# A change to a kernel

A Trainium2 kernel in Tile. Each change is traced through the code before it is run; then its result is given, and at the end why.

## The inputs

The reference program's inputs, by name, type and shape:

~~~text
L0_attn_x: float32 [8, 512, 128]
L0_attn_w_qkv: float32 [384, 128]
L0_attn_w_out: float32 [128, 128]
L0_ffn_w1_w: float32 [512, 128]
L0_ffn_w1_s: float32 [512]
L0_ffn_w2_w: float32 [512, 128]
L0_ffn_w2_s: float32 [512]
L0_ffn_h1_w: float32 [512, 512]
L0_ffn_h1_s: float32 [512]
L0_ffn_h2_w: float32 [512, 512]
L0_ffn_h2_s: float32 [512]
L0_ffn_w3_w: float32 [128, 512]
L0_ffn_w3_s: float32 [128]
L1_attn_Wq: float32 [128, 1024]
L1_attn_Wk: float32 [128, 1024]
L1_attn_Wv: float32 [128, 1024]
L1_attn_W_pre_th: float32 [16, 16]
L1_attn_W_post_th: float32 [16, 16]
L1_attn_mem_k: float32 [16, 4, 64]
L1_attn_mem_v: float32 [16, 4, 64]
L1_attn_head_scale_params: float32 [1, 16, 1, 1]
L1_attn_Wg: float32 [128, 1024]
L1_attn_bg: float32 [1024]
L1_attn_Wo: float32 [1024, 128]
L1_ffn_gate_w: float32 [16, 128]
L1_ffn_w1: float32 [16, 64, 128]
L1_ffn_w3: float32 [16, 64, 128]
L1_ffn_w2: float32 [16, 128, 64]
L1_ffn_sw1: float32 [64, 128]
L1_ffn_sw3: float32 [64, 128]
L1_ffn_sw2: float32 [128, 64]
~~~

## The kernel

This version passes the check below. Parts that the changes do not touch are left out, as marked.

~~~python
import math
from contextlib import ExitStack
import concourse.bass as bass
import concourse.tile as tile
from concourse import mybir
from concourse.bass import ds, ts
from concourse._compat import with_exitstack
F32 = mybir.dt.float32
F32R = mybir.dt.float32r
BF16 = mybir.dt.bfloat16
AF = mybir.ActivationFunctionType
ALU = mybir.AluOpType
AX = mybir.AxisListType
PSUM = bass.MemoryType.PSUM
P = 128
B, S, D = 8, 512, 128
NT = S // P
# ... lines 18 to 24 left out
H1, DH = 16, 64
NC = H1 * DH // P
NMEM = 4
TOPK = 64
QK_SCALE = 10.0
GI = P // H1
NG = P // GI
NE, EH = 16, 64
NEC = NE * EH // P
# ... lines 34 to 41 left out
    def pool(self, ctx, name, bufs=1, side="left", space=None):
# ... lines 43 to 61 left out
        for lo in range(0, n, 512):
# ... lines 63 to 70 left out
        for src, at in self.pieces(stage, name, shape):
# ... lines 72 to 74 left out
        hi = pool.tile(shape, F32R, tag=f"{name}_hi", name=f"{name}_hi")
        lo = pool.tile(shape, F32R, tag=f"{name}_lo", name=f"{name}_lo")
        for src, at in self.pieces(stage, name, shape):
# ... lines 78 to 92 left out
        hi = sb.tile([P, S], F32R, tag="xT_hi", name=f"xTh{name}")
        lo = sb.tile([P, S], F32R, tag="xT_lo", name=f"xTl{name}")
# ... lines 95 to 99 left out
        st = pool.tile([P, NT, 6], F32, tag="ln_st", name=f"ln_st{name}", bufs=2)
# ... lines 101 to 112 left out
class Rotary(Phase):
    def run(self, ctx, xa, then):
        tc, nc = self.tc, self.nc
        V, A, G = nc.vector, nc.scalar, nc.gpsimd
        wp = self.pool(ctx, "a0w")
        sb = self.pool(ctx, "a0", 2)
        ps = self.pool(ctx, "a0p", 2, space=PSUM)
# ... lines 120 to 173 left out
                    hi = sb.tile([P, S], F32R, tag="hi", name=f"{what}h{b}", bufs=1)
                    lo = sb.tile([P, S], F32R, tag="lo", name=f"{what}l{b}", bufs=1)
# ... lines 176 to 203 left out
        def maxima(b, m, r, a0):
# ... lines 205 to 208 left out
            if (r, a0) == (0, 0):
                live[b, m, "nm"] = sb.tile([P, NT, 4], F32, tag="nm", name=f"nm{b}_{m}")
            nm = live[b, m, "nm"]
# ... lines 212 to 234 left out
        def weights(b, h):
# ... lines 236 to 239 left out
            for tiles in ((0,), (1,), (2, 3)):
                p = ps.tile([P, S], F32, tag="st", name=f"st{b}_{h}_{tiles[0]}", bufs=3)
                lo = first[tiles[0]]
                hi = lo
                for t in tiles:
                    at, n = first[t] - lo, S - t * P
# ... lines 246 to 268 left out
        def divide(b, r):
# ... lines 270 to 275 left out
            rec = sb.tile([P, H0], F32, tag="rec", name=f"rec{b}_{r}")
# ... lines 277 to 333 left out
class FeedForward(Phase):
# ... lines 335 to 339 left out
        self.s3 = self.load(wp, "s3", [P, 1])
# ... lines 341 to 346 left out
    def run(self, ctx, side, xa, xs, then):
        nc = self.nc
        V, A, G = nc.vector, nc.scalar, nc.gpsimd
        sb = self.pool(ctx, "ff", 1, side)
        ps = self.pool(ctx, "ffp", 6, space=PSUM)
        ident, unroot, sc, s3 = self.ident, self.unroot, self.sc, self.s3
# ... lines 353 to 356 left out
        def halves(u, tag, name, hi=None):
# ... lines 358 to 384 left out
        def hidden(layer):
            def run(b):
                x, h = live[b]
                out = []
                for c in range(NHC):
# ... lines 390 to 399 left out
                    A.activation(u, p, AF.Gelu, scale=sc[:, 2 + layer, c : c + 1])
# ... lines 401 to 403 left out
        def output(b):
            x, h = live.pop(b)
# ... lines 406 to 409 left out
            A.mul(yT, p, s3)
# ... lines 411 to 417 left out
class Talking(Phase):
    def __init__(self, tc, a, ident, dram, xs, xo, flag):
# ... lines 420 to 425 left out
        self.v = each("tv", [P, NT, H1 * DH])
        self.vlast = each("tvl", [NMEM, H1 * DH])
        self.g = each("tg", [S, H1 * DH])
    def project_weights(self, ctx, side, stage):
        wp = self.pool(ctx, "tpw", side=side)
        self.w = [self.split(wp, stage, n, [P, H1 * DH]) for n in ("wq", "wvv", "wk", "wg")]
        self.gbias = self.load(wp, "bgrow", [P, H1 * DH])
        self.memk = self.load(wp, "memk", [NC * NMEM, 2, DH])
    def project(self, ctx, side):
        tc, nc = self.tc, self.nc
        sb = self.pool(ctx, "tp", 2, side)
        ps = self.pool(ctx, "tpp", 2, space=PSUM)
# ... lines 438 to 443 left out
        def norms(sq, parts, n, name):
            rn = sb.tile([P, n], F32, tag=f"rn{n}", name=f"rn{name}", bufs=3)[:parts]
            nc.vector.tensor_reduce(rn, sq, AX.X, ALU.add)
            nc.scalar.activation(rn, rn, AF.Sqrt)
            nc.vector.tensor_scalar_max(rn, rn, 1e-12)
            nc.vector.reciprocal(rn, rn)
            return rn.unsqueeze(2).to_broadcast([parts, n, DH])
# ... lines 451 to 460 left out
        nc.scalar.copy(memkT, pm)
        for t in xT:
            nc.vector.memset(t[:, :, :NMEM].bitcast(F32), 0.0)
        def fetch(b):
# ... lines 465 to 471 left out
            nc.scalar.copy(hi, flat)
            nc.vector.tensor_tensor(lo, flat, hi, ALU.subtract)
        def rows(b, lo, n, w, name):
            p = ps.tile([P, H1 * DH], F32, tag="mm", name=name, bufs=3)
            for half in range(2):
                self.product(
                    p[:n, ts(half, 512)],
                    [t[:, b, lo : lo + n] for t in xT],
                    [t[:, ts(half, 512)] for t in w],
                )
            return p
        def finish(b, t, what, u):
            n = f"{what}{b}_{t}"
            to = sb.tile([P, NC, P], F32, tag=f"{what}T", name=f"tp{n}")
            for half in range(2):
                pt = ps.tile([P, 4, P], F32, tag="t", name=f"pt{n}_{half}")
                for c in range(4):
                    nc.tensor.transpose(pt[:, c, :], u[:, ts(4 * half + c, P)], ident)
                if what == "k":
                    nc.scalar.copy(to[:, ts(half, 4), :], pt)
                else:
                    nc.scalar.copy(
                        to[:, ts(half, 4), :].rearrange("p k (a m c) -> p (k a) c m", a=4, c=4),
# ... lines 495 to 504 left out
        for b in range(B):
            if b + 1 < B:
                fetch(b + 1)
            for t in range(NT):
                for what, w in (("q", wq), ("v", wv), ("k", wk)):
                    n = f"{what}{b}_{t}"
                    if what == "v":
                        v = sb.tile([P, H1 * DH], F32, tag="v", name=f"tpv{b}_{t}")
                        p = rows(b, t * P, P, wv, f"p{n}")
                        nc.scalar.copy(v, p)
# ... lines 515 to 520 left out
                    p = rows(b, NMEM + t * P, P, w, f"p{n}")
                    sq = sb.tile([P, H1 * DH], F32, tag="sq", name=f"sq{n}")
                    nc.scalar.activation(sq, p, AF.Square)
                    rn = norms(sq.rearrange("p (h d) -> p h d", d=DH), P, H1, n)
                    u = sb.tile([P, H1, DH], F32, tag="u", name=f"u{n}", bufs=3)
                    nc.vector.tensor_mul(u, p.rearrange("p (h d) -> p h d", d=DH), rn)
                    wait.append((b, t, what, u.rearrange("p h d -> p (h d)")))
                    if len(wait) > 1:
                        finish(*wait.pop(0))
            v = sb.tile([NMEM, H1 * DH], F32, tag="vl", name=f"tpvl{b}", bufs=1)
            p = rows(b, S, NMEM, wv, f"pvl{b}")
            nc.vector.tensor_copy(v, p[:NMEM])
            nc.sync.dma_start(self.vlast[b], v)
        while wait:
            finish(*wait.pop(0))
        for b in range(B):
            for t in range(NT):
                p = rows(b, NMEM + t * P, P, wg, f"pg{b}_{t}")
                g = sb.tile([P, H1 * DH], F32, tag="g", name=f"tpg{b}_{t}", bufs=4)
# ... lines 540 to 542 left out
    def attend_weights(self, ctx, side):
# ... lines 544 to 547 left out
        postmix = self.load(wp, "postmix", [P, P])
        guess = self.load(wp, "guess", [P, 4, NT * NG])
        places = self.load(wp, "places", [P, WIN + 1])
        wo = self.load(wp, "wo", [P, NC, D])
        hscale = self.load(wp, "hscale", [P, NC])
        nc.vector.tensor_mul(wo, wo, hscale.unsqueeze(2).to_broadcast([P, NC, D]))
        last = wp.tile([NMEM, H1, NG // 4, GI], F32, tag="last", name="last")
        nc.vector.memset(last, 0.0)
        index = wp.tile([P, B * NT * NG], F32, tag="index", name="index")
        narrow = []
        for n, shape in (("rowof", [GI, P]), ("ahead", [GI, GI])):
            t = wp.tile(shape, BF16, tag=n, name=n)
            stage = index[:GI, : shape[1]]
# ... lines 561 to 563 left out
        nc.gpsimd.memset(index, 0.0)
        q = wp.tile([P, NC, 2, P], F32, tag="q", name="q")
        nc.gpsimd.memset(q, 0.0)
        roots = [self.constant(wp, "root", 0.5), self.constant(wp, "unroot", -0.5)]
        self.mixes = premix, postmix, guess, places, wo, last, narrow, q, index, roots
    def attend(self, ctx, side, then):
        tc, nc = self.tc, self.nc
        V, A, G = nc.vector, nc.scalar, nc.gpsimd
        premix, postmix, guess, places, wo, last, narrow, q, index, roots = self.mixes
        ident = self.ident
        (rowof, ahead), (root, unroot) = narrow, roots
        sb = self.pool(ctx, "ta", 1, side)
# ... lines 576 to 582 stand in the diff
        def width(r, i):
            return NMEM + r * P + GI * (i + 1)
        def parts(w):
            return [(0, w)] if w <= 512 else [(0, w // 2), (w // 2, w)]
        def side(r):
            return ("s", NMEM + 2 * P) if r < 2 else ("l", W)
        def needs(r, i):
            return r or i >= NG // 2
        def fetch_keys(b):
            keys[b] = kT = sb.tile([P, NC, W], F32, tag="kT", name=f"kT{b}")
            nc.sync.dma_start(kT, self.k[b])
        def fetch_values(b):
            v = sb.tile([P, NT, H1 * DH], F32, tag="v", name=f"v{b}")
            nc.sync.dma_start(v, self.v[b])
            vl = sb.tile([NMEM, H1 * DH], F32, tag="vl", name=f"vl{b}")
# ... lines 598 to 603 left out
        def products(b, r, h):
            if h == 0:
                tag, w = side(r)
                tiles[b, r, "d"] = sb.tile([P, H1, w], F32, tag=f"d{tag}", name=f"d{b}_{r}")
            d, kT = tiles[b, r, "d"], keys[b]
            for lo, hi in parts(NMEM + (r + 1) * P):
# ... lines 610 to 617 left out
                A.copy(d[:, h, lo:hi], p[:, : hi - lo])
        def turn(b, r, i):
            d = tiles[b, r, "d"]
            w = width(r, i)
            dg = sb.tile([P, W], F32, tag="dg", name=f"dg{b}_{r}_{i}", bufs=4)
            p0 = 32 * (i // 4) + i % 4
            nc.sync.dma_start(dg[:, :w], d[p0 : p0 + 4 * (GI - 1) + 1 : 4, :, :w])
            turned[b, r, i] = dg
        def block(g):
            n = f"_{g // BL}"
            st = {"x": [], "n": n}
# ... lines 629 to 635 stand in the diff
            b, r, i = seq[g]
            st, j = state[g // BL], g % BL
            dg = turned.pop((b, r, i))
            w = width(r, i)
            x = sb.tile([P, W], F32, tag="x", name=f"x{b}_{r}_{i}", bufs=NX)
            for k, (lo, hi) in enumerate(parts(w)):
                p = ps.tile([P, 512], F32, tag="px", name=f"px{b}_{r}_{i}_{lo}")
                n = hi - lo
                nc.tensor.matmul(p[:, :n], premix, dg[:, lo:hi], start=True, stop=(hi < w))
                if hi == w:
                    nc.tensor.matmul(p[:, n - GI : n], rowof, ahead, start=False, stop=True)
                to = st["mx"][:, j : j + 1]
                if k:
                    to = sm.tile([P, 1], F32, tag="mx1", name=f"mx1{b}_{r}_{i}")
                V.tensor_scalar(
                    x[:, lo:hi], p[:, :n], 1.0, None, ALU.mult, ALU.max, accum_out=to
                )
                if k:
                    m = st["mx"][:, j : j + 1]
                    V.tensor_tensor(m, m, to, ALU.max)
            if needs(r, i):
                bn = sm.tile([P, 6], F32, tag="bn", name=f"bn{b}_{r}_{i}", bufs=4)
                V.bn_stats(bn, x[:, : w - GI : BN])
                V.bn_aggr(st["mv"][:, j, :], bn)
            st["x"].append(x)
        def count(k, j, bias, to):
            b, r, i = seq[k * BL + j]
            w = width(r, i)
            dump = sb.tile([P, W], BF16, tag="dump", name=f"du{k}_{j}")
            x = state[k]["x"][j]
            A.activation(
                dump[:, :w], x[:, :w], AF.Sign, bias=bias[:, j : j + 1], accum_out=to[:, j : j + 1]
            )
        def search(k, j):
            b, r, i0 = seq[k * BL]
# ... lines 671 to 677 stand in the diff
            cols = slice(r * NG + i0, r * NG + i0 + BL)
            nz, gs, cw = (guess[:, k, cols] for k in range(3))
            if j == 0:
                sd, a1, nt, gap = (small(n) for n in ("sd", "a1", "nt", "gap"))
                V.tensor_scalar(sd, st["mv"][:, :, 1], 0.0, None, ALU.max)
                G.tensor_tensor(sd, sd, root.to_broadcast([P, BL]), ALU.pow)
                G.tensor_tensor(a1, sd, nz, ALU.mult)
                G.tensor_tensor(nt, a1, st["mv"][:, :, 0], ALU.subtract)
                G.tensor_tensor(gap, sd, gs, ALU.mult)
                st.update(nt=nt, gap=gap, s1=small("s1"), s2=small("s2"))
                for jj in range(BL):
                    count(k, jj, st["nt"], st["s1"])
            if j == 1:
                dd, u1, nt2 = small("dd", 2, BL), small("u1"), small("nt2")
                G.tensor_tensor(dd[:, 0], st["s1"], cw, ALU.add)
                G.tensor_tensor(u1, dd[:, 0], st["gap"], ALU.mult)
                G.tensor_tensor(nt2, st["nt"], u1, ALU.subtract)
                st.update(dd=dd, nt2=nt2)
                for jj in range(BL):
# ... lines 697 to 713 stand in the diff
            small = st["small"]
# ... lines 715 to 753 stand in the diff
                at.unsqueeze(2).to_broadcast([P, BL, WIN + 1]),
                places.unsqueeze(1).to_broadcast([P, BL, WIN + 1]),
# ... lines 756 to 812 stand in the diff
                        h = 4 * a + c
                        nc.tensor.matmul(
                            p[ts(a, 32), c, :],
                            at[:, t, h, :, :].rearrange("p j m -> p (j m)"),
                            v[:, t, ts(h, DH)],
                            start=(t == 0),
                            stop=(t == r and not spill),
                        )
                if spill:
                    for a in range(4):
                        h = 4 * a + c
                        nc.tensor.matmul(
                            p[ts(a, 32), c, :],
                            last[:, h, :, :].rearrange("p j m -> p (j m)"),
                            v[:NMEM, r + 1, ts(h, DH)] if r + 1 < NT else vl[:, ts(h, DH)],
# ... lines 828 to 836 stand in the diff
                tiles[b, r, "o"] = sb.tile([P, 2, 4, P], F32, tag="o", name=f"o{b}_{r}")
            A.copy(
                tiles[b, r, "o"][:, :, :, ts(blk, 32)],
                p.rearrange("p c (a n) -> p c a n", a=4),
            )
            if spill:
                finish(b, r)
        def finish(b, r):
            o = tiles.pop((b, r, "o"))
            y = ps.tile([P, D], F32, tag="av", name=f"y{b}_{r}")
            for c in range(NC):
                nc.tensor.matmul(y, o[:, c % 2, c // 2, :], wo[:, c, :], start=(c == 0), stop=(c == NC - 1))
            x = sm.tile([P, D], F32, tag="res", name=f"res{b}_{r}", bufs=2)
            nc.sync.dma_start(x, self.xs[b][:, r, :])
            V.tensor_add(x, x, y)
            st = sm.tile([P, 6], F32, tag="lnst", name=f"lnst{b}_{r}")
            mv = sm.tile([P, 2], F32, tag="lnmv", name=f"lnmv{b}_{r}")
            V.bn_stats(st, x)
            V.bn_aggr(mv, st)
            V.tensor_scalar(mv[:, 1:2], mv[:, 1:2], EPS, None, ALU.add)
            G.tensor_tensor(mv[:, 1:2], mv[:, 1:2], unroot, ALU.pow)
            V.tensor_scalar(x, x, mv[:, 0:1], mv[:, 1:2], ALU.subtract, ALU.mult)
# ... lines 859 to 861 left out
        for h in range(H1):
            products(*order[0], h)
        fetch_rows(*order[1])
        for g in range(LEAD):
            turn(*seq[g])
        fetch_values(0)
        nblocks = len(seq) // BL
        for g in range(len(seq) + AT[-1] + BL):
            T, i = g // NG, g % NG
            if g < len(seq):
                if g % BL == 0:
                    block(g)
                if g + LEAD < len(seq):
                    turn(*seq[g + LEAD])
                mix(g)
            for at, stage in zip(AT, (search, choose, weigh)):
                k, j = (g - at) // BL, (g - at) % BL
                if 0 <= k < nblocks:
# ... lines 880 to 886 stand in the diff
                if i < H1 // 2:
                    products(*order[T + 1], 2 * i)
                    products(*order[T + 1], 2 * i + 1)
                elif i == H1 // 2 and T + 2 < len(order):
                    if order[T + 2][0] != order[T + 1][0]:
                        fetch_keys(order[T + 2][0])
                    ins = fetch_rows(*order[T + 2])
                    if T + 3 == len(order):
                        with tc.issue_after(ins.ins):
                            then(lambda n: sb.tile([P, W], F32, tag="y", name=n, bufs=3))
        far = sm.tile([P, 1], F32, tag="far", name="far", bufs=1)
        V.tensor_mul(index, index, index)
        V.tensor_reduce(far, index, AX.X, ALU.max)
        p = ps.tile([1, P], F32, tag="av", name="pfar")
        nc.tensor.transpose(p, far, ident)
        most = sm.tile([1, 1], F32, tag="most", name="most", bufs=1)
        V.tensor_reduce(most, p, AX.X, ALU.max)
# ... lines 904 to 910 stand in the diff
    def weights(self, stage):
        nc, wp = self.nc, self.wp
        self.identr = wp.tile([P, P], F32R, tag="identr", name="identr")
        nc.vector.tensor_copy(self.identr, self.ident)
        self.unroot = self.constant(wp, "unroot", -0.5)
        self.gw = self.load(wp, "gate", [P, NE])
        self.e1, self.e3 = (self.split(wp, stage, n, [P, NE * EH]) for n in ("e1", "e3"))
        self.s1, self.s3 = (self.split(wp, stage, n, [P, EH]) for n in ("s1", "s3e"))
    def run(self, ctx, side, xo, out):
        nc = self.nc
        V, A, G = nc.vector, nc.scalar, nc.gpsimd
        sb = self.pool(ctx, "ex", 2, side)
        ps = self.pool(ctx, "exp", 2, space=PSUM)
        ident, identr, unroot, gw = self.ident, self.identr, self.unroot, self.gw
        e1, e3, s1, s3 = self.e1, self.e3, self.s1, self.s3
# ... lines 926 to 932 left out
        for k in range(2):
            t = sb.tile([P, NT, 2, 32], F32R, tag=f"comb{k}", name=f"comb{k}", bufs=1)
            G.memset(t.bitcast(F32), 0.0)
            combs.append(t)
        live = {}
        def halves(u, parts, name):
# ... lines 939 to 941 left out
            G.tensor_tensor(lo, u, hi, ALU.subtract)
            return hi, lo
        def route(b):
# ... lines 945 to 951 left out
            A.copy(xT, pT)
# ... lines 953 to 955 left out
            G.tensor_tensor(lo, xT, hi, ALU.subtract)
# ... lines 957 to 960 left out
            nm = sb.tile([P, NT], F32, tag="nm", name=f"nm{b}")
            V.tensor_reduce(nm, p, AX.X, ALU.max, negate=True)
            e = sb.tile([P, NT, NE], F32, tag="e", name=f"e{b}")
            V.tensor_tensor(e, p, nm.unsqueeze(2).to_broadcast([P, NT, NE]), ALU.add)
            A.activation(e, e, AF.Exp)
# ... lines 966 to 968 left out
            total = sb.tile([P, NT], F32, tag="total", name=f"total{b}")
            V.tensor_reduce(total, e, AX.X, ALU.add)
            V.reciprocal(total, total)
            V.tensor_mul(pr[:, :, :NE], e, total.unsqueeze(2).to_broadcast([P, NT, NE]))
            yield
            best = sb.tile([P, NT, 8], F32, tag="best", name=f"best{b}")
            rest = sb.tile([P, NT, NE + 4], F32, tag="rest", name=f"rest{b}")
            for t in range(NT):
                V.max(best[:, t, :], pr[:, t, :])
            V.memset(best[:, :, 4:], -1.0)
            yield
            for t in range(NT):
                V.match_replace(rest[:, t, :], best[:, t, :], pr[:, t, :], -2.0)
            chosen = sb.tile([P, NT, NE], F32, tag="chosen", name=f"chosen{b}")
            V.scalar_tensor_tensor(
                chosen, rest[:, :, :NE], -1.5, pr[:, :, :NE], ALU.is_lt, ALU.mult
# ... lines 985 to 987 left out
            V.tensor_reduce(four, chosen, AX.X, ALU.add)
            V.reciprocal(four, four)
            V.tensor_mul(chosen, chosen, four.unsqueeze(2).to_broadcast([P, NT, NE]))
            comb = combs[b % 2]
            V.tensor_copy(comb[:, :, 0, :NE], chosen)
            V.tensor_tensor(comb[:, :, 1, :NE], chosen, comb[:, :, 0, :NE], ALU.subtract)
# ... lines 994 to 1000 left out
            A.copy(cT, pc)
            live[b] = x, (hi, lo), cT
            yield
        def act(b, c):
            _, xT, cT = live[b]
            n = P if c < NEC else EH
            w1, w3 = (e1, e3) if c < NEC else (s1, s3)
            at = ts(c, P) if c < NEC else slice(0, EH)
            p1 = ps.tile([P, S], F32, tag="mm", name=f"pe1_{b}_{c}", bufs=5)[:n]
            self.product(p1, [w[:, at] for w in w1], xT)
            p3 = ps.tile([P, S], F32, tag="mm", name=f"pe3_{b}_{c}", bufs=5)[:n]
            self.product(p3, [w[:, at] for w in w3], xT)
            u = sb.tile([P, S], F32, tag="u", name=f"u{b}_{c}", bufs=4)[:n]
            A.activation(u, p1, AF.Silu)
# ... lines 1015 to 1020 left out
        def output(b, c):
            a = live.pop((b, c))
# ... lines 1023 to 1027 left out
        def finish(b):
            yT = sb.tile([P, S], F32, tag="yT", name=f"yT{b}")
            A.copy(yT, live.pop((b, "y")))
# ... lines 1031 to 1033 left out
            x = live.pop(b)[0]
# ... lines 1035 to 1037 left out
        for _ in route(0):
            pass
        late = []
        for b in range(B):
            way = route(b + 1) if b + 1 < B else iter(())
            for c in range(NEC + 1):
                act(b, c)
                late.append((b, c))
                if len(late) > 2:
                    output(*late.pop(0))
# ... lines 1048 to 1053 left out
class AnyTalking:
# ... lines 1055 to 1066 left out
    def layernorm(self, pool, b):
        nc, x = self.nc, self.x
        st = pool.tile([P, NT, 6], F32, tag="ln_st", name=f"ln_st{b}", bufs=2)
# ... lines 1070 to 1075 left out
        nc.scalar.activation(rs, mv[:, :, 1], AF.Sqrt, bias=self.eps)
        nc.vector.reciprocal(rs, rs)
        for t in range(NT):
            nc.vector.tensor_scalar(
# ... lines 1080 to 1083 left out
                ALU.subtract,
                ALU.mult,
# ... lines 1086 to 1089 left out
        ps = psum.tile([P, 512], F32, tag=tag, name=f"xTp{b}_{tiles[0]}")
# ... lines 1091 to 1095 left out
    def run(self, ctx):
        tc, nc = self.tc, self.nc
        wp = ctx.enter_context(tc.tile_pool(name="a1w", bufs=1))
        sb = ctx.enter_context(tc.tile_pool(name="a1", bufs=2))
        ps = ctx.enter_context(tc.tile_pool(name="a1p", bufs=2, space=PSUM))
# ... lines 1101 to 1131 left out
        def prepare(b, t):
# ... lines 1133 to 1140 left out
            for what, w in (("q", wq), ("k", wk)):
                n = sb.tile([P, H1, DH], F32, tag=what, name=f"{what}{b}_{t}", bufs=1)
                for half in range(2):
                    p = ps.tile([P, 512], F32, tag="mm", name=f"p{what}{b}_{t}_{half}")
                    nc.tensor.matmul(p, xT, w[:, ts(half, 512)], start=True, stop=True)
                    nc.scalar.copy(
                        n[:, ts(half, 8), :], p.rearrange("p (h d) -> p h d", d=DH)
                    )
                normalized(sb, n, P, H1, f"{what}{b}_{t}")
                flat = n.rearrange("p h d -> p (h d)")
                for half in range(2):
                    p = ps.tile([P, 4, P], F32, tag="mm", name=f"p{what}T{b}_{t}_{half}")
                    for c in range(4):
                        nc.tensor.transpose(
                            p[:, c, :], flat[:, ts(4 * half + c, P)], self.ident
                        )
                    if what == "q":
                        nc.scalar.copy(qT[:, ts(half, 4), :], p)
                    else:
                        nc.scalar.copy(kT[:, ts(half, 4), NMEM + t * P : NMEM + (t + 1) * P], p)
            for half in range(2):
                p = ps.tile([P, 512], F32, tag="mm", name=f"pv{b}_{t}_{half}")
                nc.tensor.matmul(p, xT, wv[:, ts(half, 512)], start=True, stop=True)
                nc.scalar.copy(v[:, t, ts(half, 512)], p)
            g = sb.tile([P, NC, P], F32, tag="g", name=f"g{b}_{t}", bufs=2)
            for half in range(2):
                p = ps.tile([P, 4, P], F32, tag="mm", name=f"pg{b}_{t}_{half}")
                for c in range(4):
                    nc.tensor.matmul(
                        p[:, c, :], wg[:, ts(4 * half + c, P)], xT, start=True, stop=True
                    )
                for c in range(4):
                    cc = 4 * half + c
                    nc.scalar.activation(
                        g[:, cc, :], p[:, c, :], AF.Sigmoid, bias=gbias[:, cc : cc + 1]
                    )
            nc.gpsimd.tensor_mul(g, g, hscale.unsqueeze(2).to_broadcast([P, NC, P]))
            ready[b, t] = qT, g
        def dots(it):
# ... lines 1180 to 1185 left out
            qs = sb.tile([P, NC, GI, H1], F32, tag="qs", name=f"qs{b}_{r}_{i}", bufs=3)
            nc.gpsimd.tensor_mul(
                qs,
                qT[:, :, ts(i, GI)].unsqueeze(3).to_broadcast([P, NC, GI, H1]),
                pre.unsqueeze(2).to_broadcast([P, NC, GI, H1]),
# ... lines 1191 to 1204 left out
            nc.scalar.copy(x[:, :w], p[:, :w])
            diag = x[:, w - P : w]
            nc.gpsimd.tensor_add(diag, diag, later[:, ds(P - GI - GI * i, P)])
            live[it] = x
        def choose(it):
            b, r, i = it
            n = f"{b}_{r}_{i}"
            x = live.pop(it)
            w = NMEM + (r + 1) * P
            best = sb.tile([P, TOPK], F32, tag="best", name=f"best{n}")
            left = sb.tile([P, NMEM + S], F32, tag="left", name=f"left{n}", bufs=1)
            src = x
            for k in range(TOPK // 8):
                nc.vector.max(best[:, ts(k, 8)], src[:, :w])
                if k == 0:
                    nm = sb.tile([P, 1], F32, tag="nmax", name=f"nmax{n}")
                    nc.scalar.mul(nm, best[:, 0:1], -1.0)
                    e = sb.tile([P, NMEM + S], F32, tag="e", name=f"e{n}", bufs=1)
                    nc.scalar.activation(e[:, :w], x[:, :w], AF.Exp, bias=nm)
                if k < TOPK // 8 - 1:
                    nc.vector.match_replace(left[:, :w], best[:, ts(k, 8)], src[:, :w], -FMAX)
                    src = left
            em = sb.tile([P, NMEM + S], F32, tag="em", name=f"em{n}", bufs=3)
            total = sb.tile([P, 1], F32, tag="total", name=f"total{n}")
            nc.vector.scalar_tensor_tensor(
                em[:, :w],
                x[:, :w],
                best[:, TOPK - 1 : TOPK],
                e[:, :w],
                ALU.is_ge,
                ALU.mult,
                accum_out=total,
            )
            rec = sb.tile([P, 1], F32, tag="rtotal", name=f"rtotal{n}")
            nc.vector.reciprocal(rec, total)
            pn = sb.tile([P, P], F32, tag="pn", name=f"pn{n}", bufs=3)
            nc.scalar.activation(pn, post, AF.Copy, scale=rec)
            live[it] = em, pn
        def mix(it):
            b, r, i = it
            n = f"{b}_{r}_{i}"
            em, pn = live.pop(it)
            if i == 0:
                at = sb.tile([P, NG, NT, P], F32, tag="at", name=f"at{b}_{r}", bufs=1)
                atm = sb.tile([NMEM, NG, P], F32, tag="atm", name=f"atm{b}_{r}", bufs=1)
                live[b, r] = at, atm
            at, atm = live[b, r]
            p = ps.tile([P, NT, P], F32, tag="p", name=f"pp{n}")
            for t in range(r + 1):
                nc.tensor.matmul(
                    p[:, t, :], em[:, NMEM + t * P : NMEM + (t + 1) * P], pn, start=True, stop=True
                )
            nc.scalar.copy(at[:, i, : r + 1, :], p[:, : r + 1, :])
            if i % 4 == 0:
                live["m"] = ps.tile([NMEM, 4, P], F32, tag="mm", name=f"pm{n}")
            nc.tensor.matmul(live["m"][:, i % 4, :], em[:, :NMEM], pn, start=True, stop=True)
            if i % 4 == 3:
                nc.scalar.copy(atm[:, i - 3 : i + 1, :], live.pop("m"))
            if i == NG - 1:
# ... lines 1264 to 1269 left out
        def finish(b, r):
            at, atm = live.pop((b, r))
            _, g = ready.pop((b, r))
            v = keys[b][1]
            og = sb.tile([P, NC, P], F32, tag="tmp", name=f"og{b}_{r}", bufs=1)
            for half in range(2):
                p = ps.tile([P, 4, P], F32, tag="mm", name=f"po{b}_{r}_{half}")
                for c in range(4):
                    for j in range(2):
                        h = 2 * (4 * half + c) + j
                        o = p[ts(j, DH), c, :].rearrange("p (g i) -> p g i", i=GI)
                        for t in range(r + 1):
                            nc.tensor.matmul(
                                o, v[:, t, ts(h, DH)], at[:, :, t, ts(h, GI)], start=(t == 0), stop=False
                            )
                        nc.tensor.matmul(
                            o, memv[:, ts(h, DH)], atm[:, :, ts(h, GI)], start=False, stop=True
                        )
                nc.vector.tensor_mul(og[:, ts(half, 4), :], p, g[:, ts(half, 4), :])
            y = ps.tile([P, D], F32, tag="mm", name=f"y{b}_{r}")
            for c in range(NC):
                nc.tensor.matmul(
                    y, og[:, c, :], wo[:, c, :], start=(c == 0), stop=(c == NC - 1)
# ... lines 1293 to 1297 left out
        pipelined(
            [(b, r, i) for b in range(B) for r in range(NT) for i in range(NG)],
            [dots, choose, mix],
        )
WIN = 16
def norm_isf(p):
    lo, hi = -9.0, 9.0
    for _ in range(80):
# ... lines 1306 to 1311 left out
def guesses():
    import numpy as np
    aim = TOPK - WIN // 2
    out = np.zeros((P, 4, NT * NG), np.float32)
    for r in range(NT):
        for i in range(NG):
            w = NMEM + r * P + GI * (i + 1)
            for m in range(GI):
                n = w - GI + m + 1
                z = norm_isf(min(aim / n, 0.97))
                pdf = math.exp(-z * z / 2) / math.sqrt(2 * math.pi)
                rows = slice(m * H1, (m + 1) * H1)
                out[rows, :, r * NG + i] = (
# ... lines 1325 to 1331 stand in the diff
def two_layers(ctx: ExitStack, tc: tile.TileContext, a, out):
    nc = tc.nc
    dram = ctx.enter_context(tc.tile_pool(name="dram", bufs=1, space=bass.MemoryType.DRAM))
    xa, xs, xo = (
        [dram.tile([P, NT, D], F32, tag=f"{n}{b}", name=f"{n}{b}") for b in range(B)]
        for n in ("xa", "xs", "xo")
    )
    keep = ctx.enter_context(tc.tile_pool(name="two", bufs=1))
    flag = keep.tile([1, 1], mybir.dt.int32, tag="flag", name="flag")
# ... lines 1341 to 1377 left out
def laid_out(i):
# ... lines 1379 to 1381 left out
    def rows(w, n):
        return w.reshape(n, w.shape[0] // n, -1).transpose(1, 0, 2)
    x = i["L0_attn_x"].reshape(B * S, D)
    t["x"] = rows(x, B * NT)
# ... lines 1386 to 1397 left out
    for h in range(H0):
        for d in range(HD0):
            for what, part, at in ((0, 0, (0, 1)), (0, 1, (2,)), (1, 0, (0, 2)), (1, 1, (1,))):
                for n in at:
# ... lines 1402 to 1410 left out
    scale = f(1.0 / math.sqrt(HD0))
    for n, s in ((0, scale), (2, f(1.0))):
# ... lines 1413 to 1415 left out
    row, col = np.arange(P)[:, None], np.arange(P)[None, :]
    t["causal"] = np.where(col > row, f(-1e30), f(0.0)).astype(f)
    t["w1"], t["w2"] = i["L0_ffn_w1_w"].T, i["L0_ffn_w2_w"].T
    for n in ("h1", "h2", "w3"):
        w = rows(i[f"L0_ffn_{n}_w"].T, NHC)
# ... lines 1421 to 1425 left out
    t["s3"] = i["L0_ffn_w3_s"][:, None]
    for to, n in (("wq", "Wq"), ("wk", "Wk"), ("wvv", "Wv"), ("wg", "Wg")):
        t[to] = i[f"L1_attn_{n}"]
    t["wo"] = rows(i["L1_attn_Wo"], NC)
    t["bg"] = i["L1_attn_bg"].reshape(NC, P).T
    t["hscale"] = np.repeat(i["L1_attn_head_scale_params"].reshape(NC, 2).T, DH, 0)
    t["pre"] = np.repeat(i["L1_attn_W_pre_th"].T.reshape(NC, 2, H1).transpose(1, 0, 2), DH, 0)
    post = np.zeros((GI, H1, H1, GI), f)
    for n in range(GI):
        post[n, :, :, n] = i["L1_attn_W_post_th"].T
    t["post"] = post.reshape(P, P)
    off = np.arange(2 * P - GI)[None, :] - (P - GI)
    t["later"] = np.where(off > row // H1, f(-FMAX), f(0.0)).astype(f)
    t["memv"] = i["L1_attn_mem_v"].transpose(1, 0, 2).reshape(NMEM, H1 * DH)
    mk = i["L1_attn_mem_k"].reshape(NC, 2, NMEM, DH)
    t["memk"] = mk.transpose(0, 2, 1, 3).reshape(NC * NMEM, 2, DH)
    for to, n in (("premix", "pre"), ("postmix", "post")):
        mix = np.zeros((GI, H1, GI, H1) if to == "premix" else (GI, H1, H1, GI), f)
        for m in range(GI):
# ... lines 1445 to 1449 left out
    t["rowof"] = np.repeat(np.eye(GI, dtype=f), H1, 1)
    t["ahead"] = np.where(np.arange(GI)[None, :] > np.arange(GI)[:, None], f(-1e30), f(0.0))
    t["guess"] = guesses()
    t["places"] = np.repeat((np.arange(17, dtype=f) - 8)[None, :], P, 0)
# ... lines 1454 to 1457 left out
    t["e2"] = rows(i["L1_ffn_w2"].transpose(0, 2, 1).reshape(NE * EH, D), NEC)
# ... lines 1459 to 1480 left out
~~~

## The check

Each version is built for the chip and then run in the instruction-level simulator with its race detector on. The run must end, and the outputs must be finite and agree with the reference within bounds. A version can fail by a data race, a semaphore race, a deadlock, NaN or inf, wrong values, a read of memory that it has not written, or a refusal by the build. The simulator fills memory that was never written with NaN and refuses most reads of bytes that still belong to an earlier tile. Tile gives a tile its slot at its first write; tiles of one tag take their slots in the order in which the code first writes them, while other ready work may be reordered; a deadlock over slots is found when the kernel is built.

## Change 1, to the kernel above

~~~diff
--- before.py
+++ after.py
@@ -576,7 +576,7 @@
         sm = self.pool(ctx, "tas", 3, side)
         ps = self.pool(ctx, "tap", 2, space=PSUM)
         W = NMEM + S
-        BL = 4
+        BL, CB = 8, 4
         order = [(b, r) for b in range(B) for r in (0, 3, 1, 2)]
         seq = [(b, r, i) for b, r in order for i in range(NG)]
         keys, values, tiles, turned, state = {}, {}, {}, {}, {}
@@ -629,7 +629,7 @@
             def small(tag, *shape):
                 return sm.tile([P, *(shape or [BL])], F32, tag=tag, name=f"{tag}{n}")
             st["small"] = small
-            st["mx"] = sm.tile([P, BL], F32, tag="mx", name=f"mx{n}", bufs=5)
+            st["mx"] = sm.tile([P, BL], F32, tag="mx", name=f"mx{n}")
             st["mv"] = small("mv", BL, 2)
             state[g // BL] = st
         def mix(g):
@@ -671,7 +671,7 @@
             st = state[k]
             small = st["small"]
             if j == 0:
-                st["nm"] = sm.tile([P, BL], F32, tag="nm", name=f"nm{k}")
+                st["nm"] = small("nm")
                 G.tensor_scalar(st["nm"], st["mx"], -1.0, 0.0, ALU.mult, ALU.add)
             if not needs(r, i0):
                 return
@@ -697,17 +697,18 @@
                     count(k, jj, st["nt2"], st["s2"])
             if j == 2:
                 dd, ab = st["dd"], small("ab", 2, BL)
-                d2, f, u2, t3 = small("d2"), small("f"), small("u2"), small("t3")
+                d2, f, u2, t3, dm = (small(n) for n in ("d2", "f", "u2", "t3", "dm"))
                 G.tensor_tensor(d2, st["s2"], cw, ALU.add)
                 G.tensor_tensor(dd[:, 1], dd[:, 0], d2, ALU.subtract)
                 V.scalar_tensor_tensor(ab, dd, -1.0, dd, ALU.mult, ALU.max)
                 V.tensor_scalar(ab, ab, 2.0, None, ALU.add)
                 V.reciprocal(f, ab[:, 1])
-                V.tensor_tensor(f, f, ab[:, 0], ALU.mult)
+                G.tensor_tensor(f, f, ab[:, 0], ALU.mult)
                 V.scalar_tensor_tensor(u2, f, 0.75, d2, ALU.min, ALU.mult)
-                V.tensor_tensor(u2, u2, st["gap"], ALU.mult)
-                V.tensor_tensor(t3, st["nt2"], u2, ALU.subtract)
-                st["nt3"] = t3
+                G.tensor_tensor(u2, u2, st["gap"], ALU.mult)
+                G.tensor_tensor(t3, u2, st["nt2"], ALU.subtract)
+                G.tensor_tensor(dm, t3, st["mx"], ALU.subtract)
+                st.update(t3=t3, dm=dm)
         def choose(k, j):
             b, r, i0 = seq[k * BL]
             st = state[k]
@@ -715,39 +716,52 @@
             i = i0 + j
             w = width(r, i)
             x = st["x"][j][:, :w]
+            if j == 0:
+                st["total"], st["vk"] = small("total"), small("vk")
+            bias = st["nm"][:, j : j + 1]
             if not needs(r, i0):
-                if i == NG // 2 - 1:
-                    y = sb.tile([P, W], F32, tag="y", name=f"y{k}", bufs=3)[:, :w]
-                    V.tensor_scalar(y, x, -1.0, None, ALU.mult)
-                    best = sm.tile([P, 8], F32, tag="low", name=f"low{k}")
-                    V.max(best, y)
-                    st["vk"] = vk = small("vk")
-                    V.tensor_scalar(
-                        vk[:, j : j + 1], best[:, w - TOPK : w - TOPK + 1], -1.0, None, ALU.mult
-                    )
+                if i < NG // 2 - 1:
+                    A.activation(x, x, AF.Exp, bias=bias, accum_out=st["total"][:, j : j + 1])
+                    return
+                A.activation(x, x, AF.Exp, bias=bias)
+                y = sb.tile([P, W], F32, tag="y", name=f"y{k}", bufs=3)[:, :w]
+                V.tensor_scalar(y, x, -1.0, None, ALU.mult)
+                best = sm.tile([P, 8], F32, tag="low", name=f"low{k}", bufs=1)
+                V.max(best, y)
+                V.tensor_scalar(
+                    st["vk"][:, j : j + 1],
+                    best[:, w - TOPK : w - TOPK + 1],
+                    -1.0,
+                    None,
+                    ALU.mult,
+                )
                 return
             if j == 0:
                 st["best"], st["s3"] = small("best", BL, WIN + 1), small("s3")
-                G.tensor_scalar(st["best"][:, :, 0], st["nt3"], -1.0, 0.0, ALU.mult, ALU.add)
+                A.activation(st["best"][:, :, 0], st["dm"], AF.Exp)
             best, s3 = st["best"], st["s3"]
             y = sb.tile([P, W], F32, tag="y", name=f"y{k}_{j}", bufs=3)[:, :w]
             A.activation(
-                y, x, AF.Sign, bias=st["nt3"][:, j : j + 1], accum_out=s3[:, j : j + 1]
+                y,
+                x,
+                AF.Sign,
+                scale=-1.0,
+                bias=st["t3"][:, j : j + 1],
+                accum_out=s3[:, j : j + 1],
             )
-            G.tensor_scalar(y, y, 1.0, -(2.0**99), ALU.add, ALU.mult)
-            G.tensor_tensor(y, y, x, ALU.add)
+            A.activation(x, x, AF.Exp, bias=bias)
+            G.tensor_tensor(y, y, x, ALU.mult)
             V.max(best[:, j, 1:9], y)
-            V.match_replace(y, best[:, j, 1:9], y, -(2.0**100))
+            V.match_replace(y, best[:, j, 1:9], y, -2.0)
             V.max(best[:, j, 9:17], y)
             if j < BL - 1:
                 return
             at = index[:, ts(k, BL)]
             V.scalar_tensor_tensor(
-                at, s3, -0.5, guess[:, 3, r * NG + i0 : r * NG + i0 + BL], ALU.mult, ALU.add
+                at, s3, 0.5, guess[:, 3, r * NG + i0 : r * NG + i0 + BL], ALU.mult, ALU.add
             )
-            tie = small("tie")
-            V.tensor_tensor(tie, best[:, :, 0], best[:, :, 1], ALU.is_equal)
-            V.scalar_tensor_tensor(at, tie, 100.0, at, ALU.mult, ALU.add)
+            V.tensor_scalar(at, at, 1.5 * 2.0**23, None, ALU.add)
+            V.tensor_scalar(at, at, 1.5 * 2.0**23, None, ALU.subtract)
             one = small("one", BL, WIN + 1)
             V.tensor_tensor(
                 one,
@@ -756,57 +770,66 @@
                 ALU.is_equal,
             )
             G.tensor_tensor(one, one, best, ALU.mult)
-            st["vk"] = vk = small("vk")
-            V.tensor_reduce(vk, one, AX.X, ALU.add)
-            V.tensor_tensor(vk, vk, st["mx"], ALU.min)
+            V.tensor_reduce(st["vk"], one, AX.X, ALU.add)
         def weigh(k, j):
             b, r, i = seq[k * BL + j]
             st = state[k]
             n = f"{b}_{r}_{i}"
-            w = width(r, i)
             end = (r + 1) * P
-            if j == 0:
-                st["at"] = sb.tile([P, NT, H1, BL, GI], F32, tag="at", name=f"at{k}", bufs=2)
+            if j % 2 == 0:
+                total = st["total"]
+                for jj in (j, j + 1):
+                    if r or i + jj - j >= NG // 2 - 1:
+                        w = width(r, i + jj - j)
+                        e = st["x"][jj][:, :w]
+                        V.scalar_tensor_tensor(
+                            e,
+                            e,
+                            st["vk"][:, jj : jj + 1],
+                            e,
+                            ALU.is_ge,
+                            ALU.mult,
+                            accum_out=total[:, jj : jj + 1],
+                        )
+                V.reciprocal(total[:, j : j + 2], total[:, j : j + 2])
+            if j % CB == 0:
+                st["at"] = sb.tile([P, NT, H1, CB, GI], F32, tag="at", name=f"at{k}_{j}", bufs=2)
             at = st["at"]
-            x = st["x"][j][:, :w]
-            total = sm.tile([P, 1], F32, tag="total", name=f"total{n}", bufs=4)
-            bias = st["nm"][:, j : j + 1]
-            if r or i >= NG // 2 - 1:
-                e = sb.tile([P, W], F32, tag="e", name=f"e{n}", bufs=2)[:, :w]
-                A.activation(e, x, AF.Exp, bias=bias)
-                vk = st["vk"][:, j : j + 1]
-                V.scalar_tensor_tensor(x, x, vk, e, ALU.is_ge, ALU.mult, accum_out=total)
-            else:
-                A.activation(x, x, AF.Exp, bias=bias, accum_out=total)
-            e = st["x"][j]
+            e, w = st["x"][j], width(r, i)
             if w < end:
                 G.memset(e[:, w:end], 0.0)
-            rec = sm.tile([P, 1], F32, tag="rec", name=f"rec{n}", bufs=4)
-            V.reciprocal(rec, total)
             pn = sb.tile([P, P], F32, tag="pn", name=f"pn{n}", bufs=2)
-            G.tensor_scalar(pn, postmix, rec, 1.0, ALU.mult, ALU.mult)
+            G.tensor_scalar(pn, postmix, st["total"][:, j : j + 1], 1.0, ALU.mult, ALU.mult)
             p = ps.tile([P, NT, P], F32, tag="pa", name=f"pa{n}")
             for t in range(r + 1):
                 nc.tensor.matmul(p[:, t, :], e[:, ts(t, P)], pn, start=True, stop=True)
             A.copy(
-                at[:, : r + 1, :, j, :],
+                at[:, : r + 1, :, j % CB, :],
                 p[:, : r + 1, :].rearrange("p t (h m) -> p t h m", m=GI),
             )
             if i == NG - 1:
                 p = ps.tile([NMEM, P], F32, tag="av", name=f"pl{n}")
                 nc.tensor.matmul(p, e[:, end : end + NMEM], pn, start=True, stop=True)
-                A.copy(last[:, :, BL - 1, :], p.rearrange("p (h m) -> p h m", m=GI))
-        def collect(k):
-            b, r, i0 = seq[k * BL]
-            at = state.pop(k)["at"]
+                A.copy(last[:, :, CB - 1, :], p.rearrange("p (h m) -> p h m", m=GI))
+            if j % CB == CB - 1:
+                collect(k, j // CB)
+        def collect(k, half):
+            b, r, i0 = seq[k * BL + half * CB]
+            at = state[k]["at"]
+            if (half + 1) * CB == BL:
+                state.pop(k)
             v, vl = values[b]
-            blk = i0 // BL
-            spill = blk == NG // BL - 1
-            g = sb.tile([P, 4, DH], F32, tag="g", name=f"g{k}", bufs=2)
+            blk = i0 // CB
+            n = f"{b}_{r}_{blk}"
+            spill = blk == NG // CB - 1
+            g = sb.tile([P, 4, DH], F32, tag="g", name=f"g{n}", bufs=2)
             rows = self.g[b][r * P + 32 * blk : r * P + 32 * (blk + 1), :]
             for a in range(4):
-                nc.sync.dma_start(g[ts(a, 32)], rows[:, ts(a, 4 * DH)].rearrange("n (c d) -> n c d", d=DH))
-            p = ps.tile([P, 4, DH], F32, tag="av", name=f"po{k}")
+                nc.sync.dma_start(
+                    g[ts(a, 32)],
+                    rows[:, ts(a, 4 * DH)].rearrange("n (c d) -> n c d", d=DH),
+                )
+            p = ps.tile([P, 4, DH], F32, tag="av", name=f"po{n}")
             for c in range(4):
                 for t in range(r + 1):
                     for a in range(4):
@@ -828,9 +851,13 @@
                             start=False,
                             stop=True,
                         )
-            og = sb.tile([P, 2, P], F32, tag="og", name=f"og{k}", bufs=2)
-            V.tensor_mul(og.rearrange("p c d -> p (c d)"), p.rearrange("p c d -> p (c d)"), g.rearrange("p c d -> p (c d)"))
-            p = ps.tile([P, 2, P], F32, tag="av", name=f"pog{k}")
+            og = sb.tile([P, 2, P], F32, tag="og", name=f"og{n}", bufs=2)
+            V.tensor_mul(
+                og.rearrange("p c d -> p (c d)"),
+                p.rearrange("p c d -> p (c d)"),
+                g.rearrange("p c d -> p (c d)"),
+            )
+            p = ps.tile([P, 2, P], F32, tag="av", name=f"pog{n}")
             for c in range(2):
                 nc.tensor.transpose(p[:, c, :], og[:, c, :], ident)
             if blk == 0:
@@ -880,7 +907,6 @@
                     stage(k, j)
             k, j = (g - AT[-1]) // BL, (g - AT[-1]) % BL
             if 0 <= k < nblocks and j == BL - 1:
-                collect(k)
                 if k + 1 < nblocks and seq[(k + 1) * BL][0] != seq[k * BL][0]:
                     fetch_values(seq[(k + 1) * BL][0])
             if T + 1 < len(order):
@@ -904,7 +930,7 @@
         V.tensor_scalar(self.flag, most, (WIN / 2) ** 2 + 0.5, None, ALU.is_gt)
 NX, BN = 18, 2
 LEAD = 3
-AT = (5, 9, 13)
+AT = (9, 13, 17)
 class Experts(Phase):
     def room(self, ctx, side):
         self.wp = self.pool(ctx, "exw", side=side)
@@ -1325,7 +1351,7 @@
                     -z,
                     0.5 / (n * pdf),
                     w - 2 * aim,
-                    TOPK - w / 2 - WIN / 2,
+                    TOPK - w / 2 - WIN / 2 - 0.25,
                 )
     return out
 @with_exitstack
~~~

### Trace

1. The diff, hunk by hunk.
   - Hunk 1: `BL, CB = 8, 4`, so every block-wide tile doubles.
   - Hunk 2: tag `mx` drops from 5 slots to the pool's 3.
   - Hunk 3: `nm` comes from `small`.
   - Hunk 4: in `search`, j == 2, several products move from V to G. It adds `dm` and changes the sign of `t3`.
   - Hunk 5: `choose` allocates `total` and `vk` at j == 0, applies Exp in place on `x`, selects on exponentials and rounds `at`. It fills `vk` either at i == 7 or in the last trip.
   - Hunk 6: `weigh` masks and sums in pairs of columns, `at` holds CB entries, and `collect(k, half)` is called from inside.
   - Hunk 7: `og` and PSUM tag `av` are renamed per `blk`.
   - Hunk 8: the outer `collect(k)` is removed.
   - Hunk 9: `AT = (9, 13, 17)`, with `NX = 18` unchanged.
   - Hunk 10: the fourth guess is lowered by 0.25.

2. Block geometry. `GI = P // H1` = 8 and `NG` = 16, so with BL = 8 each (b, r) has two blocks, i0 = 0 and i0 = 8. `needs(r, i)` for r = 0 changes at i = 8, exactly on a block edge, so no block mixes the two cases. The order starts with r = 0: block 0 is not needed and block 1 is. `len(seq)` is 8·4·16 = 512, giving 64 blocks.

3. Is `x` reused too early? Element e is first written by `mix` at g = e. `weigh` reads it at g = e + 17, and the element that takes its slot is e + 18. `mix` stands before the stages in one trip, but g = e + 18 comes after the trip e + 17, so 18 slots suffice. The paired masking at even j touches e and e + 1, both live. Element 0 is weighed at g = 17 and element 18 is mixed at g = 18. The last element, 511, is weighed at g = 528, inside the range 512 + 17 + 8 = 537. This closes.

4. Does `search` see a full block? Block k is mixed in trips 8k to 8k + 7. `search(k, 0)` runs at 8k + 9, so all eight columns of `mx` are written, and those of `mv` where `needs` holds. The steps j = 1 and j = 2 run at 8k + 10 and 8k + 11. `choose(k, 0)` runs at 8k + 13 and finds `t3` and `dm`. The last reader of `mx` is now `dm` at 8k + 11, and its slot is wanted again at 8k + 24. Three slots hold.

5. Engine legality of the moved operations. `f`, `ab`, `u2`, `gap`, `t3`, `nt2`, `dm` and `mx` are all SBUF tiles from `sm`. The Trainium skill's PSUM page bars GpSimd from PSUM only, and none of these operands is there. `pn` on G reads `postmix` and a [P, 1] column of `total`, also SBUF.

6. Signs. `t3 = u2 - nt2` is the negated old `nt3`, that is, the threshold itself. Sign with `scale=-1.0` and bias `t3` gives sign(t3 - x), so `y` is positive below the threshold. Multiplied by exp(x - max), values below the threshold are positive and the rest negative. `best[:, :, 0]` is exp(t3 - mx). `s3` has the opposite sign and its factor is 0.5 instead of -0.5. These agree.

7. The unneeded block's `vk`. For block 0, `choose(0, 7)` runs at g = 20 and writes `vk[:, 7:8]`. `weigh(0, 6)` runs at g = 23 and is the only pair whose test `i + jj - j >= NG // 2 - 1` holds, for jj = 7. Columns 0 to 6 of `vk` are never written, but they are never read either. `total` columns 0 to 6 come from Exp accumulators and column 7 from the masking. This closes.

8. Is the needed block's `vk` written before `weigh` reads it? In `choose`, j == 0 only makes the tile: `st["total"], st["vk"] = small("total"), small("vk")`. The trips with j < 7 leave at `if j < BL - 1: return`. The only write is `V.tensor_reduce(st["vk"], one, AX.X, ALU.add)` in trip j = 7. The loop calls `stage(k, j)` with `k, j = (g - at) // BL, (g - at) % BL`, so:
   - `choose(k, 7)` runs at g = 8k + 13 + 7 = 8k + 20;
   - `weigh(k, 0)` runs at g = 8k + 17.

   For block 1 the write comes at g = 28 and the read at g = 25.

9. Does a condition keep that read away? At g = 25, `weigh(1, 0)` has r = 0, i = 8 and j = 0. `j % 2 == 0` holds, and for jj = 0 and 1 the test gives 8 >= 7 and 9 >= 7. Both issue `scalar_tensor_tensor` with `st["vk"][:, jj : jj + 1]`. `weigh(1, 2)` at g = 27 reads columns 2 and 3, still before g = 28. At g = 28 `choose` precedes `weigh` within the trip, so only columns 4 onward are read correctly. With the old numbers, `choose(k, 3)` was at 4k + 12 and `weigh(k, 0)` at 4k + 13. The new distance between the two stages is still 4, while a block takes 8 trips.

10. Can dependency tracking put this right? It orders accesses by the order in which the code makes them; a read traced before the write gets no edge from it. `vk` of block 1 is a fresh tile with no earlier write under that name. Its slot is given at the first write, which is later, so the read finds no written bytes of its own tile. Other slots of the tag belong to other tiles.

11. The remaining places. `collect(k, half)` runs at j = 3 and j = 7, after the matching `A.copy` into `at`. `state.pop(k)` happens only at the second half, and no stage uses block k later. `last[:, :, CB - 1, :]` is index 3 of NG // 4 = 4, in bounds. `fetch_values` still follows the last `collect` of a batch. The `e` tag is gone, and `x` and `at` keep their sizes, so large SBUF tiles do not grow.

12. Weighing. Slots, signs, engines and block edges close. The pipeline distance does not: the first needed block masks with four threshold columns that nothing has written, on every schedule and every later needed block too. The forecast is a failure as a read of a tile before any write to it. Whether it is stopped while Tile places the tile or by the simulator is not shown by the printed lines; the fault is the same unwritten read.

Verdict before the run: it reads memory that it has not written, or goes out of bounds (chance of passing: 3 in 100).

### Result

The version read memory that it had not written, or went out of bounds.

~~~text
RuntimeError: Attempt to read data for sbuf tensor vk_1_11926 (id: 1349) accessed memory that's potentially conflicting with
  - ffx7_8137 (line 365, id: 814)
~~~

## Trying a fix

Step 8 found it: `vk_1_11926` (id 1349) is block 1's `vk`, read at g = 25, written at g = 28. Its bytes still belong to `ffx7_8137` (id 814), whose line 365 is left out. As long as the needed block's `vk` is written only in trip j = 7, weighing must follow choosing by at least seven trips; `NX = 18` suffices for weighing at 17.

~~~diff
--- before.py
+++ after.py
@@ -931,5 +931,5 @@
 NX, BN = 18, 2
 LEAD = 3
-AT = (9, 13, 17)
+AT = (7, 10, 17)
 class Experts(Phase):
     def room(self, ctx, side):
~~~

`choose(k, 7)` and `weigh(k, 0)` now share trip 8k + 17, with choosing traced first. `search(k, 0)` follows `mix` of column 7 in trip 8k + 7, and `search(k, 2)` at 8k + 9 precedes choosing at 8k + 10. Weighing stays at 17, so 18 `x` slots suffice and no tile grows. What remains is a fault in the exponential selection that the first error hid; it looks unlikely. Chance of passing: 87 in 100.

The patched version passed the check.

The run confirms that the new offsets close the unwritten read and show no second fault in the check; the patched version was not run on a chip. The patch cures the fault, keeping the whole change but `AT`. It gives up slack: `search` starts in the trip of the block's last `mix`, and `choose` ends in the trip where `weigh` starts. Weighing at 20 with `NX` at least 21 would also put the write first, but three more `x` slots do not fit in SBUF beside this kernel's other tiles.

## Why change 1 failed

The check refuses a read of bytes that still belong to an earlier tile, and in Tile a read traced before its tile's first write gets no edge to wait for that write. Before the change a block took four trips, no more than the distance between `choose` and `weigh`, so the code wrote the threshold before it read it, and Tile made the read wait for that write.

A chip would be harmed too (not run): by the code, the mask `ALU.is_ge` would compare with leftover bytes.

The trace in hindsight. Steps 8 and 9 decided it, and their trips hold on a recount. Step 1 says that "every block-wide tile doubles", which is too wide: `at` has CB = 4 entries where it had BL = 4, as step 11 notes. Its line on hunk 7 is loose: the tiles under PSUM tag `av` get new names, and the tag itself stays. Step 3's count holds for the patched version as well, since weighing stays at offset 17; step 4's trips for `search` and `choose` move earlier there. Step 12 left open whether the build or the simulator stops the read; the message reports an attempted read of data, so likely the simulator.

To carry over. When a block size in a staged pipeline grows while the stage offsets keep their distance, compute for each value passed between stages the trip of its write and of the first read in a later stage; within one trip, the order of the code decides. Here the distance stayed 4 while the block went from 4 to 8 trips.
